# A change to a kernel

A Trainium2 kernel in raw Bass. Each change is traced through the code before it is run; then its result is given, and at the end why.

## The inputs

From the reference program:

~~~python
kernel_name = 'mk_vit_tower_d1_tok_img768_r4_5d4c5c'
~~~

The reference program's inputs, by name, type and shape:

~~~text
x: float32 [16, 3, 112, 112]
L0_tok_conv1_w: float32 [64, 3, 3, 3]
L0_tok_conv1_b: float32 [64]
L0_tok_gn1_g: float32 [64]
L0_tok_gn1_b: float32 [64]
L0_tok_rconv1_w: float32 [64, 64, 3, 3]
L0_tok_rconv1_b: float32 [64]
L0_tok_gn2_g: float32 [64]
L0_tok_gn2_b: float32 [64]
L0_tok_rconv2_w: float32 [64, 64, 3, 3]
L0_tok_rconv2_b: float32 [64]
L0_tok_proj_w: float32 [192, 64, 16, 16]
L0_tok_proj_b: float32 [192]
L0_tok_row_emb: float32 [256, 192]
L0_tok_col_emb: float32 [256, 192]
L0_attn_Wqkv: float32 [192, 576]
L0_attn_bqkv: float32 [576]
L0_attn_Wproj: float32 [192, 192]
L0_attn_bproj: float32 [192]
L0_ffn_gumbel_weights: float32 [3]
L0_ffn_n1l_g: float32 [192]
L0_ffn_n1l_b: float32 [192]
L0_ffn_n1s_g: float32 [192]
L0_ffn_n1s_b: float32 [192]
L0_ffn_w_qkv: float32 [192, 576]
L0_ffn_w_proj: float32 [192, 192]
L0_ffn_b_proj: float32 [192]
L0_ffn_n2l_g: float32 [192]
L0_ffn_n2l_b: float32 [192]
L0_ffn_n2s_g: float32 [192]
L0_ffn_n2s_b: float32 [192]
L0_ffn_w_fc1: float32 [192, 768]
L0_ffn_b_fc1: float32 [768]
L0_ffn_w_fc2: float32 [768, 192]
L0_ffn_b_fc2: float32 [192]
~~~

## The kernel

This version passes the check below. Parts that the changes do not touch are left out, as marked.

~~~python
import concourse.bass as bass
# ... lines 2 to 9 stand in the diff
ROWS = B * HP
NPAT = ROWS * HP
SL, WD = 9, 18
PAD = SL * WD
HALF = 8 * P
U = 8
Q = 4
UNITS = NPAT // U
GU = 14
GROUPS = UNITS // GU
G = GU * U
# ... lines 21 to 26 left out
TR, TP = 55, 64
DENSE = SL * P
NCH = 12
# ... lines 30 to 35 stand in the diff
MID = 48
LOW_STORES = 8
STORES = 3 + 18 + 8
MEANS_AT, CONV1_AT = 10, 13
class Chain:
    def __init__(self, eng, sem, base):
        self.eng, self.sem, self.at = eng, sem, base
    def did(self, ins):
        ins.then_inc(self.sem, 1)
# ... lines 45 to 51 stand in the diff
        def sb(name, shape, dt=F32):
# ... lines 53 to 72 stand in the diff
        w1s = sb("w1s", [KC, 128], F16)
        grp = sb("grp", [128, 128])
        par = sb("par", [128, 7])
        bn6 = [sb(f"bn6_{s}", [128, U, 6]) for s in range(2)]
# ... lines 77 to 82 left out
        gsh = [sb(f"gsh_{s}", [128, U]) for s in range(2)]
        wid = sb("wid", [128, 3, U])
        wid2 = sb("wid2", [128, U, 2])
# ... lines 86 to 99 stand in the diff
        n += 12 * 7 * PAD
        fwd, fwl, twd, twl = (b0[:, n + at:n + at + k] for at, k in ((0, 576), (576, 768), (1344, 2 * TP), (1344 + 2 * TP, TP)))
# ... lines 102 to 112 left out
        w1st32 = wst[0:KC, 2880:3008]
        xsm = g2f[0:ROWS, :, :].rearrange("p a b -> p (a b)")
# ... lines 115 to 124 stand in the diff
        s_scr, s_zero, s_padz = sem("x_stored"), sem("zero_tile"), sem("pads_zeroed")
        s_wid = sem("parameters_widened")
# ... lines 127 to 137 left out
        s_mv = sem("variance_chain")
        s_g1, s_sp1h, s_sp1 = sem("gelu1_done"), sem("split1_hi"), sem("split1_done")
# ... lines 140 to 150 stand in the diff
            with eng.Fori(0, (GROUPS - 1) // 2) as i:
# ... lines 152 to 160 left out
        def _(sp):
# ... lines 162 to 164 left out
            for dst, name in ((fd32, "fdup"), (fl32, "flow"), (td32, "tdup"), (tl32, "tband")):
                sp.dma_start(dst, a[name]).then_inc(s_wld, 16)
# ... lines 167 to 280 left out
            def load_low(i):
                sp.dma_start(b1[:, LAST[i] * E:LAST[i + 1] * E],
                             wlod.ap()[:, LAST[i] * E:LAST[i + 1] * E]).then_inc(s_wl[i], 16)
            sp.wait_ge(s_pj, GROUPS)
# ... lines 285 to 292 left out
            for e in range(2):
                sp.dma_start(tbias[:, e, :], ts[e * (E // 2):(e + 1) * (E // 2), TR - 1, :]).then_inc(s_tb, 16)
# ... lines 295 to 300 left out
            load_colour(3)
# ... lines 302 to 317 stand in the diff
            gp.memset(half_neg[:, :], -0.5).then_inc(s_cst, 1)
# ... lines 319 to 359 left out
        def _(act):
# ... lines 361 to 386 left out
            def gelu1(k, q, guard=True):
# ... lines 388 to 390 left out
                for m in range(Q):
                    ins = nc.scalar.activation(g1f[:, q * Q + m, :], c1[q][:, m * HALF:(m + 1) * HALF], ACT.Gelu,
# ... lines 393 to 405 left out
            def gelu2_at(u, q, p):
                act.wait_ge(s_sh, 2 * u + q + 5)
                act.wait_ge(s_sp2, 2 * u + q + 1)
                for m in range(Q):
                    ins = nc.scalar.activation(g2f[:, q * Q + m, :], rc[p][q][:, m * HALF:(m + 1) * HALF], ACT.Gelu,
# ... lines 411 to 443 left out
        def _(pe):
            def run(gen, count=None):
                last = None
                for k, last in enumerate(gen):
                    if count is not None and k + 1 == count:
                        break
                return last
# ... lines 451 to 477 left out
            def fold_step(i, p, first, last=False):
# ... lines 479 to 496 left out
                for k, bank in enumerate((pj[:, 0:192], pj[:, 192:384], rc[1 - p][1][:, 0:192])):
                    for m, w in enumerate((twd[:, 0:TP], twd[:, TP:2 * TP], twl)):
                        for h in range(2):
                            done = nc.tensor.matmul(bank[TP * h:TP * h + TP, :], w,
# ... lines 501 to 528 left out
            def project(b, n0, n1, whole=False):
                for n in range(n0, n1):
# ... lines 531 to 533 left out
                    tiles = ((0, 0), (64, MID))
# ... lines 535 to 547 left out
            def emit(u, q, p, g, b, first, pairs_done, s_idx=None):
# ... lines 549 to 562 left out
                done = [0, 0]
# ... lines 564 to 599 left out
            pe.sem_inc(s_pc, 2)
            pe.sem_inc(s_pj, 1)
# ... lines 602 to 611 left out
            pe.wait_ge(s_sp2, 2 * GU * GROUPS + 2)
            pe.wait_ge(s_pjr, GROUPS)
# ... lines 614 to 620 stand in the diff
            for p in range(2):
# ... lines 622 to 624 left out
            for t in (td32[:, 0:TP], td32[:, TP:2 * TP], tl32):
                v.tensor_tensor(t[:, TR - 1:TR], par[:, 0:1], par[:, 6:7], ALU.add).then_inc(s_wprep, 1)
# ... lines 627 to 629 left out
            for src, dst in doubled:
                v.tensor_scalar(dst, src, WS, None, ALU.mult).then_inc(s_wprep, 1)
            for n, (src, dst) in enumerate(doubled):
                dve.wait_ge(s_wprep, 4 + n)
                v.scalar_tensor_tensor(dst[CH:128], src[CH:128], WS, dst[CH:128], ALU.mult, ALU.subtract).then_inc(s_wprep, 1)
            for src, dst in ((fl32, fwl), (tl32, twl), (lst32, low)):
                v.tensor_scalar(dst, src, WS, None, ALU.mult).then_inc(s_wprep, 1)
            v.tensor_scalar(w1hl[:, 0, :], w1st32, WS, None, ALU.mult).then_inc(s_wprep, 1)
            dve.wait_ge(s_wprep, 13)
            v.scalar_tensor_tensor(w1hl[:, 1, :], w1st32, WS, w1hl[:, 0, :], ALU.mult, ALU.subtract).then_inc(s_wprep, 1)
            def proj_split(i, p, first):
# ... lines 641 to 646 left out
                src = stage[p].rearrange("p (r x) -> p r x", x=P * Q)
# ... lines 648 to 663 left out
            for k in range(21):
                ins = v.bn_aggr(xmv[:, k, :], x6[:, k, :])
# ... lines 666 to 685 left out
            def image_split(q):
                c, pr = q // 2, q % 2
                src = xt[:, c].rearrange("p w (r k j) -> p w r k j", k=2, j=P)[:, :, :, pr, :]
                dst = [xhl[:, 6 * h + q, :].rearrange("p (w r j) -> p w r j", w=7, r=SL)[:, :, 1:9, 1:17]
# ... lines 690 to 706 left out
            for s in range(2):
                v.tensor_scalar(wid[:, 0, s * Q:s * Q + Q], one[:, 0:Q], 0.0, par[:, 3 * s:3 * s + 1], ALU.mult, ALU.add)
                for e in range(2):
                    ins = v.tensor_scalar(wid2[:, s * Q:s * Q + Q, e], one[:, 0:Q], 0.0, par[:, 3 * s:3 * s + 1], ALU.mult, ALU.add)
# ... lines 711 to 741 left out
            def split1(k, q, p, doubled):
# ... lines 743 to 745 left out
                src = g1f[:, q * Q:q * Q + Q, :].rearrange("p g (r w) -> p g r w", w=P)
# ... lines 747 to 751 left out
            def split2(k, q, buf, slot):
                dve.wait_ge(s_sp2h, k + 1)
                src = g2f[:, q * Q:q * Q + Q, :]
# ... lines 755 to 781 left out
            def tokens(g):
# ... lines 783 to 831 left out
            for c in range(C):
                for half in range(2):
                    dve.wait_ge(s_tc[half], 32 * (c + 1))
                    for ky in range(3):
                        for kx in range(3):
# ... lines 837 to 840 left out
                            for e in range(2):
# ... lines 842 to 844 left out
                                dve.wait_ge(s_wz, n - 1)
                                v.tensor_tensor(o, o, T[:, 3 * ky + kx, off:off + 8, lo - kx + 1:hi - kx + 1],
                                                ALU.add).then_inc(s_wz, 1)
                                n += 1
                    dve.wait_ge(s_wz, n)
                    v.sem_inc(s_tcd, 1)
            dve.wait_ge(s_tb, 32)
            for e in range(2):
# ... lines 853 to 890 stand in the diff
        ve = sb("ve", [128, NT])
# ... lines 892 to 931 stand in the diff
        kb_r, sc_p, sc_r, ex, pt_p, pt_c = (sem("kblocks"), sem("scores"), sem("scores_shifted"), sem("exp"),
                                           sem("pT_psum"), sem("pT_copied"))
        y_p, y_c, yt_p, yt_c, o_p, o_c = (sem("y_psum"), sem("y_done"), sem("yT_psum"), sem("yT_copied"),
# ... lines 935 to 937 left out
        block = ctx.enter_context(nc.Block())
# ... lines 939 to 964 stand in the diff
            ld(wqkv[1][:, :, :], a["wqkv2"].rearrange("(k p) n -> p k n", k=2))
# ... lines 966 to 971 stand in the diff
            ld(w1[:, :, :], a["w1"].rearrange("(k p) n -> p k n", k=2))
            ld(b1[:, :], a["b1"])
            ld(w2[:, :, :], a["w2"].rearrange("(k p) n -> p k n", p=128))
            ld(gw[:, :], a["gw"])
            for t in range(NT):
                sp.wait_ge(m_c, t + 1)
# ... lines 978 to 984 stand in the diff
            nc.gpsimd.memset(ones[:, :], 1.0).then_inc(zer, 1)
            for i in range(2):
# ... lines 987 to 992 stand in the diff
            def kblocks(at, t):
                n = at * NT + t
                pool.wait_ge(qk_c, 8 * at + 8)
                if n >= 2:
                    pool.wait_ge(sc_p, n - 1)
                for i in range(2):
                    for k in range(2):
                        src = qkT[:, 2 + k, t * 128 + 64 * i:t * 128 + 64 * i + TI]
                        ins = nc.gpsimd.tensor_tensor(
                            kb[n % 2][:, i, k, :, :], src.unsqueeze(1).broadcast_to((HC, HT, TI)),
                            hmask[:, :].unsqueeze(2).broadcast_to((HC, HT, TI)), ALU.mult)
                ins.then_inc(kb_r, 1)
# ... lines 1005 to 1017 left out
        def _(act):
# ... lines 1019 to 1035 stand in the diff
                    act.wait_ge(ln_tp, n * NT + t + 1)
                    for k in range(2):
# ... lines 1038 to 1042 left out
            def attention(at):
                for m in range(4):
                    for hf in range(2):
                        n = 2 * m + hf
# ... lines 1047 to 1063 stand in the diff
                        for k in range(2):
                            act.wait_ge(pt_p, 2 * n + k + 1)
                            m = (4, 2)[k]
                            copy(pT[:, 4 * k:4 * k + m, :], bank[4 + k][:, 0:m * 128].rearrange("p (a b) -> p a b", a=m), pt_c)
                    if t >= 1:
                        act.wait_ge(yt_p, n)
# ... lines 1070 to 1076 stand in the diff
            attention(1)
            transposed(2, 4)
            for n, (v, j) in enumerate([(0, j) for j in range(6)] + PASSES):
                act.wait_ge(h_p, n + 1)
                nc.scalar.activation(hid[v][:, j, :], bank[LAYER1[n]][:, :], ACT.Gelu,
                                     bias=b1[:, j:j + 1], scale=1.0).then_inc(h_c, 1)
        @block.tensor
        def _(pe):
# ... lines 1085 to 1099 stand in the diff
            mm(bank[7][:, 0:E], ones[:, :], brow[:, 0, :], start=True, stop=True).then_inc(rows_p, 1)
            def xt(t):
# ... lines 1102 to 1117 stand in the diff
                    pe.wait_ge(tk_c, t - 3)
                o = bank[4 + t % 4][:, 0:E]
# ... lines 1120 to 1123 left out
                last.then_inc(tk_p, 1)
# ... lines 1125 to 1133 left out
            def attention(at, n_tc):
                w = wqkv[at]
                pe.wait_ge(ln_tc, n_tc)
                for m in range(4):
                    for hf in range(2):
                        n = 2 * m + hf
                        if n >= 4:
                            pe.wait_ge(qk_c, 8 * at + n - 3)
                        for k in range(2):
# ... lines 1143 to 1155 stand in the diff
                def scores(t):
                    n = at * NT + t
                    pe.wait_ge(kb_r, n + 1)
                    if n >= 2:
                        pe.wait_ge(sc_r, n - 1)
                    for k in range(2):
# ... lines 1162 to 1173 stand in the diff
                        pe.wait_ge(ex, n + 1)
                        for j in range(HT):
# ... lines 1176 to 1180 left out
                    if t >= 1:
                        pe.wait_ge(y_c, n)
                        if n >= 2:
                            pe.wait_ge(o_c, n - 1)
                        for k in range(2):
                            last = nc.tensor.transpose(bank[7][0:HC, k * 128:(k + 1) * 128], y[:, k * HC:(k + 1) * HC],
                                                       ident[:, :])
# ... lines 1188 to 1199 stand in the diff
                        pe.wait_ge(yt_c, n)
# ... lines 1201 to 1207 left out
            pe.wait_ge(d_wb, 16 * NWB)
            pe.wait_ge(tk_c, NT)
            for k in range(2):
                last = mm(bank[7][0:1, 0:E], vb[:, k:k + 1], wpr[0][0:HC, k, :], start=(k == 0), stop=(k == 1))
# ... lines 1212 to 1217 stand in the diff
            attention(1, 4 * NT)
# ... lines 1219 to 1229 left out
            def first_layer(n, v, j):
# ... lines 1231 to 1234 left out
                k, rows = (1, HC) if v == 1 else (0, HC if v == 2 else E // 3)
# ... lines 1236 to 1257 left out
        def _(dve):
            v = nc.vector
            count = [0]
            def link(ins):
                count[0] += 1
                ins.then_inc(dch, 1)
                dve.wait_ge(dch, count[0])
            def variance(n, t, x):
                link(v.bn_stats(st6[:, t, :], x[:, t, :]))
                link(v.bn_aggr(mv[:, t, :], st6[:, t, :]))
                v.tensor_scalar(ve[:, t:t + 1], mv[:, t, 1:2], EPS, None, ALU.add).then_inc(ln_v[n], 1)
            def normed(n, t, x, dst):
                dve.wait_ge(ln_r[n], t + 1)
                v.tensor_scalar(dst[:, t, :], x[:, t, :], mv[:, t, 0:1], rs[:, t:t + 1], ALU.subtract,
                                ALU.mult).then_inc(ln_x[n], 1)
# ... lines 1273 to 1279 stand in the diff
                dve.wait_ge(tk_c, t + 1)
                variance(0, t, h)
                if t >= 1:
                    normed(0, t - 1, h, xn)
            dve.wait_ge(zer, 5)
            dve.wait_ge(rows_p, 1)
            link(v.tensor_tensor(pos[:, 0, :], pos[:, 0, :], bank[7][:, 0:E], ALU.add))
            v.sem_inc(rows_c, 1)
            for k in range(NT // 2):
                dve.wait_ge(d_x[k], 64 + 64 * (k == NT // 2 - 1))
                tiles = embt[:, 2 * k:2 * k + 2, :]
                for m in range(2):
                    link(v.tensor_tensor(tiles, tiles, pos[:, m, :].unsqueeze(1).broadcast_to((128, 2, E)), ALU.add))
                for t in (2 * k, 2 * k + 1):
                    token(t)
            normed(0, NT - 1, h, xn)
# ... lines 1296 to 1301 stand in the diff
            for i, c in enumerate((E, E // 2, E // 3)):
                link(v.tensor_scalar(mrow[:, 0:c], mrow[:, 0:c], gw[0:1, i:i + 1], None, ALU.add))
            link(v.tensor_tensor(wpr[2][HC:HC + 1, 0, :], brow[:, 2, :], mrow[:, :], ALU.mult))
# ... lines 1305 to 1310 left out
            def attention(at, x):
                def soft(t):
                    n = at * NT + t
                    dve.wait_ge(sc_p, n + 1)
# ... lines 1315 to 1352 stand in the diff
                        dve.wait_ge(o_c, n)
                        norms(at, t - 1)
            def norms(at, t):
# ... lines 1356 to 1364 left out
                else:
                    if t < NT:
                        variance(3, t, x2)
                    if 1 <= t <= NT:
                        normed(3, t - 1, x2, xn)
                        ins = v.tensor_tensor(h[:, t - 1, :], h[:, t - 1, :], x2[:, t - 1, :], ALU.add)
# ... lines 1371 to 1378 left out
            for half in range(2):
                rows = h[:, 4 * half:4 * half + 4, :]
                ins = v.tensor_tensor(rows, rows, bank[7][:, half * E:(half + 1) * E].unsqueeze(1).broadcast_to((128, 4, E)), ALU.add)
            link(ins)
            v.sem_inc(rows_c, 1)
            for half in range(2):
                for t in range(4):
                    n = 4 * half + t
                    dve.wait_ge(m_p, n + 1)
                    v.tensor_tensor(h[:, n, :], h[:, n, :], bank[4 + t][:, 0:E], ALU.add).then_inc(m_c, 1)
def build_program(nc, a, out):
# ... lines 1390 to 1398 stand in the diff
    o["x"] = inp["x"].reshape(B, C, HP, P, HP, P).transpose(1, 0, 2, 4, 3, 5).reshape(C, ROWS, HP, P * P)
# ... lines 1400 to 1414 left out
    w1 = tokp["conv1_w"]
# ... lines 1416 to 1421 left out
    for kx in range(3):
        for c in range(C):
            for dy in range(4):
                par, up = dy % 2, dy // 2
                rows = [up * 54 + kx * 18 + 6 * k + 2 * c + par for k in range(3)]
# ... lines 1427 to 1442 left out
    at = []
# ... lines 1444 to 1447 left out
    pos = np.zeros((2, 64, 2, E), tokp["row_emb"].dtype)
# ... lines 1449 to 1483 left out
~~~

## The check

Each version is built for the chip and then run in the instruction-level simulator with its race detector on. The run must end, and the outputs must be finite and agree with the reference within bounds. A version can fail by a data race, a semaphore race, a deadlock, NaN or inf, wrong values, a read of memory that it has not written, or a refusal by the build. The simulator fills memory that was never written with NaN and refuses most reads of bytes that still belong to an earlier tile. The race detector takes semaphore waits and drains, with what follows from them, as order. Queue order serves between TensorE's matmuls and transposes, except in the row-tile case below; on another engine it does not order a compute instruction's write after an earlier compute instruction's read, whatever the distance. It also counts as data races, when nothing orders them, two engines on one PSUM bank and 32-partition quadrant, reads included; two matmuls from different row tiles of one tiling mode into one bank and quadrant; and two Pool instructions in which different Q7 cores both read or both write the same 16 partitions, the cores being counted from each operand's start partition. A wait on an engine's compute instruction covers its earlier compute instructions. Most reads of SBUF or PSUM bytes last written under another tensor's name are refused, padding included.

## Change 1, to the kernel above

~~~diff
--- before.py
+++ after.py
@@ -2,8 +2,9 @@
 from concourse import mybir
 from contextlib import ExitStack
 import itertools
+import math
 import numpy as np
-F32, F16 = mybir.dt.float32, mybir.dt.float16
+F32, F16, BF16 = mybir.dt.float32, mybir.dt.float16, mybir.dt.bfloat16
 ALU, ACT = mybir.AluOpType, mybir.ActivationFunctionType
 B, C, P, CH, E = 16, 3, 16, 64, 192
 HP = 7
@@ -30,6 +31,11 @@
 CHN = [11] * 8 + [10] * 4
 CHS = [sum(CHN[:c]) for c in range(NCH)]
 WCH = 12
+WALL = (HALF + 2 * WCH) * E
+WR = C * P * P
+MIDDLE = HALF // 2
+NT = 8
+TI = HP * HP
 LAST = (0, 8, 24, 50, 76, 102, 128)
 W_READY = 14
 HB = U * PAD + WD
@@ -45,7 +51,60 @@
         self.at = self.at + 1
     def wait(self):
         self.eng.wait_ge(self.sem, self.at)
-def build_front(nc, a, emb, xs, ts, wrd):
+class Shared:
+    def __init__(self, nc, ctx):
+        def sb(name, shape, dt=F32):
+            return ctx.enter_context(nc.sbuf_tensor("sb_" + name, shape, dt))
+        def sem(name):
+            return ctx.enter_context(nc.semaphore("h_" + name))
+        self.wa = sb("wall_arena", [128, WALL + 4 * G * HALF], F16)
+        self.f32q = sb("f32q", [128, U * DENSE])
+        self.g2f = sb("g2f", [128, U, HALF])
+        self.tok = sb("tok", [128, E])
+        self.two = [ctx.enter_context(nc.psum_tensor(n, [128, 1024], F32)) for n in ("rc0", "rc1", "c1", "pj_st")]
+        self.bank = [self.two[i // 2][:, 512 * (i % 2):512 * (i % 2) + 512] for i in range(8)]
+        self.wr = [self.f32q[0:E // 2, 0:WR + 1],
+                   self.g2f[0:E // 2, :, :].rearrange("p a b -> p (a b)")[:, 0:WR + 1]]
+        self.top = {"whi": 0, "whi_end": MIDDLE * E, "b1": WALL, "b1_end": WALL + MIDDLE * E, "b0": WALL + 2 * G * HALF}
+        self.xst = self.take("whi", 128, NT, WR)
+        self.embt = self.take("b1", 128, NT, E)
+        self.ident = self.take("b1", 128, 128)
+        self.pos = self.take("b1", 128, 2, E)
+        self.pjb = self.take("b1", 1, E)
+        self.brow = self.take("b1", 1, 4, E)
+        self.brow2 = self.take("b1", 1, 2, E)
+        self.d_w, self.d_id = sem("weights"), sem("identity")
+        self.d_x = [sem(f"tokens{k}") for k in range(NT // 2)]
+        self.s_emb, self.xt_p = sem("emb_stored"), sem("xT_psum")
+    def take(self, region, parts, *shape):
+        n = math.prod(shape)
+        at = self.top[region]
+        self.top[region] = at + 2 * n
+        view = self.wa[0:parts, at:at + 2 * n].bitcast(F32)
+        if len(shape) == 2:
+            view = view.rearrange("p (a b) -> p a b", a=shape[0])
+        if len(shape) == 3:
+            view = view.rearrange("p (a b c) -> p a b c", a=shape[0], b=shape[1])
+        return view
+def tile_loads(k, src):
+    width = src.shape[1]
+    for i in range(2):
+        n = 2 - (k == NT // 2 - 1 and i == 1)
+        yield (slice(64 * i, 64 * i + 64), slice(2 * k, 2 * k + n),
+               bass.AP(tensor=src.tensor, offset=(4 * k + i) * TI * width,
+                       ap=[[width, 64], [2 * TI * width, n], [1, width]]))
+    if k == NT // 2 - 1:
+        yield slice(64, 64 + TI), NT - 1, src[NPAT - TI:NPAT, :]
+        yield slice(64 + TI, 128), NT - 1, src[0:64 - TI, :]
+def patch_transposes(nc, sh, t):
+    for k in range(2):
+        for j in range((4, 2)[k]):
+            m = 4 * k + j
+            last = nc.tensor.transpose(sh.bank[2 * (t % 2) + k][:, j * 128:(j + 1) * 128],
+                                       sh.xst[:, t, m * 128:(m + 1) * 128], sh.ident[:, :])
+        last.then_inc(sh.xt_p, 1)
+        yield k
+def build_front(nc, a, emb, xs, ts, sh):
     scr = nc.dram_tensor("x_planes", (18, PLANE), F16)
     wlod = nc.dram_tensor("w_lo", (128, HALF * E), F16)
     with ExitStack() as ctx:
@@ -53,20 +112,17 @@
             return ctx.enter_context(nc.sbuf_tensor("sb_" + name, shape, dt))
         def sem(name):
             return ctx.enter_context(nc.semaphore(name))
-        WALL = (HALF + 2 * WCH) * E
         TOT = WALL + 4 * G * HALF
-        wa = sb("wall_arena", [128, TOT], F16)
+        wa, f32q, g2f, tok, s_emb = sh.wa, sh.f32q, sh.g2f, sh.tok, sh.s_emb
         wall = wa[:, 0:WALL]
         b1, b0 = wa[:, WALL:WALL + 2 * G * HALF], wa[:, WALL + 2 * G * HALF:TOT]
         whi = wall[:, 0:HALF * E].rearrange("p (n e) -> p n e", e=E)
         wlo = wall[:, HALF * E:WALL].rearrange("p (b n e) -> p b n e", b=2, e=E)
         g2 = [b[:, :].rearrange("p (h g n) -> p h g n", h=2, g=G) for b in (b0, b1)]
-        f32q = sb("f32q", [128, U * DENSE])
         g1f = f32q[:, 0:U * HALF].rearrange("p (g n) -> p g n", g=U)
         acts = [sb(f"acts_{i}", [128, 3, HB], F16) for i in range(2)]
         hfull = sb("hst", [128, U * PAD], F16)
         hst = [hfull[:, q * Q * PAD:(q + 1) * Q * PAD] for q in range(2)]
-        g2f = sb("g2f", [128, U, HALF])
         im = [sb(f"im_{i}", [KC, U * PAD], F16) for i in range(2)]
         rwd = sb("rwd", [128, 9, CH], F16)
         rwl = sb("rwl", [128, 12, CH], F16)
@@ -86,14 +142,12 @@
         zeros = sb("zeros", [128, U])
         half_neg = sb("half_neg", [128, U])
         half_pos = sb("half_pos", [128, 21])
-        tok = sb("tok", [128, E])
         COL = 9 * DENSE
         spare = (b1[:, HALF * E:HALF * E + 2 * COL], wall[:, HALF * E:HALF * E + 2 * COL])
         tc_ = [[t.bitcast(F32)[0:E // 2].rearrange("p (t s x) -> p t s x", t=9, x=P) for t in pair_]
                for pair_ in ([x[:, :, :].rearrange("p a b -> p (a b)")[:, 0:2 * COL] for x in acts], spare)]
         tbias = b1[0:E // 2, HALF * E + 2 * COL:HALF * E + 2 * COL + 4 * DENSE].bitcast(F32).rearrange("p (e n) -> p e n", e=2)
-        WR = C * P * P
-        wr = [f32q[0:E // 2, 0:WR + 1], g2f[0:E // 2, :, :].rearrange("p a b -> p (a b)")[:, 0:WR + 1]]
+        wr = sh.wr
         n = 2 * C * 7 * 256
         xt = b0[0:ROWS, 0:n].bitcast(F32).rearrange("p (c w n) -> p c w n", c=C, w=7)
         xhl = b0[0:ROWS, n:n + 12 * 7 * PAD].rearrange("p (q n) -> p q n", q=12)
@@ -115,10 +169,8 @@
         x6 = xsm[:, 0:126].rearrange("p (k n) -> p k n", n=6)
         xmv = xsm[:, 126:168].rearrange("p (k n) -> p k n", n=2)
         xsd = xsm[:, 168:231].rearrange("p (k n) -> p k n", k=3)
-        rc = [[ctx.enter_context(nc.psum_tensor(f"rc{i}{q}", [128, 512], F32)) for q in range(2)] for i in range(2)]
-        c1 = [ctx.enter_context(nc.psum_tensor(f"c1_{q}", [128, 512], F32)) for q in range(2)]
-        pj = ctx.enter_context(nc.psum_tensor("pj", [128, 512], F32))
-        st = ctx.enter_context(nc.psum_tensor("st", [128, 512], F32))
+        rc = [[sh.bank[2 * i + q] for q in range(2)] for i in range(2)]
+        c1, pj, st = sh.bank[4:6], sh.bank[6], sh.bank[7]
         s_wld, s_xld, s_wprep, s_w1s = sem("weights_loaded"), sem("x_loaded"), sem("weights_prepared"), sem("w1_placed")
         s_cst, s_xvar, s_xstd, s_xz, s_xhl, s_xch = (sem("constants"), sem("x_var"), sem("x_std"), sem("x_zeroed"),
                                                sem("x_split"), sem("x_chain"))
@@ -140,11 +192,12 @@
         s_rowz = sem("first_rows_zeroed")
         s_dup = [[sem(f"hi_doubled{p}{q}") for q in range(2)] for p in range(2)]
         s_g2, s_sp2h, s_sp2 = sem("gelu2_done"), sem("split2_hi"), sem("split2_done")
-        s_pc, s_pj, s_pjr, s_emb = sem("chunk_used"), sem("projected"), sem("tokens_out"), sem("emb_stored")
+        s_pc, s_pj, s_pjr = sem("chunk_used"), sem("projected"), sem("tokens_out")
+        s_half = sem("projection_past_middle")
         s_tkh = sem("tokens_high_part")
         s_tc, s_tb = [sem(f"fold_colour{i}") for i in range(2)], sem("fold_bias")
         s_wl = [sem(f"w_low_piece{i}") for i in range(len(LAST) - 1)]
-        s_tcd, s_wz, s_wr = sem("colour_summed"), sem("wr_sums"), sem("wr_stored")
+        s_tcd, s_wz = sem("colour_summed"), sem("wr_sums")
         block = ctx.enter_context(nc.Block())
         def over_groups(eng, group):
             group(0, 0, True)
@@ -302,16 +355,27 @@
             load_low(5)
             load_colour(4)
             load_colour(5)
-            sp.wait_ge(s_tcd, 2 * C + 1)
-            for e in range(2):
-                sp.dma_start(wrd[e * (E // 2):(e + 1) * (E // 2), :], wr[e]).then_inc(s_wr, 16)
+            def load_tiles(k, dst, src):
+                for parts, tiles, rows in tile_loads(k, src):
+                    sp.dma_start(dst[parts, tiles, :], rows).then_inc(sh.d_x[k], 16)
+            sp.wait_ge(s_half, 1)
+            sp.wait_ge(s_emb, 32 * GROUPS)
+            sp.dma_start(sh.ident, a["ident"]).then_inc(sh.d_id, 16)
+            load_tiles(0, sh.xst, xs)
+            load_tiles(0, sh.embt, emb)
+            load_tiles(1, sh.xst, xs)
+            for dst, src in ((sh.pos, a["pos"]), (sh.pjb, a["proj_b"]), (sh.brow[:, 1:3, :], a["brow"]),
+                             (sh.brow2[:, 0, :], a["b2"])):
+                sp.dma_start(dst, src).then_inc(sh.d_w, 16)
+            load_tiles(1, sh.embt, emb)
+            load_tiles(2, sh.xst, xs)
             sp.wait_ge(s_pjr, GROUPS + 1)
             store_tokens((GROUPS - 1) * G)
-            sp.wait_ge(s_emb, 32 * GROUPS + 32)
+            load_tiles(3, sh.xst, xs)
+            load_tiles(2, sh.embt, emb)
             for q in range(2):
                 sp.wait_ge(s_dup[0][q], 64 * (UNITS // 2 + 1))
             sp.wait_ge(s_im[0], 32 * (UNITS // 2 + 2))
-            sp.wait_ge(s_wr, 32)
         @block.gpsimd
         def _(pool):
             gp = nc.gpsimd
@@ -614,7 +678,13 @@
             for i in range(len(LAST) - 1):
                 pe.wait_ge(s_wl[i], 16)
                 last = run(project(0, LAST[i], LAST[i + 1], True))
+                if LAST[i] < MIDDLE <= LAST[i + 1]:
+                    last.then_inc(s_half, 1)
             last.then_inc(s_pj, 1)
+            pe.wait_ge(sh.d_id, 16)
+            pe.wait_ge(sh.d_x[0], 64 * 2)
+            for t in range(2):
+                run(patch_transposes(nc, sh, t))
         @block.vector
         def _(dve):
             v = nc.vector
@@ -853,38 +923,34 @@
                 ins = v.tensor_reduce(wr[e][:, WR:WR + 1], tbias[:, e, :], mybir.AxisListType.X, ALU.add)
             ins.then_inc(s_tcd, 1)
             tokens(GROUPS - 1)
-NT = 8
-TI = HP * HP
 NH, HS = 12, 16
 HID = 4 * E
 HC = E // 2
 HT = NH // 2
 NTOK = NT * 128
 LOWEST = float(np.finfo(np.float32).min)
-def build_tail(nc, a, emb, xs, wrd, out):
+def build_tail(nc, a, emb, sh, out):
     with ExitStack() as ctx:
         def sb(name, shape, dt=F32):
             return ctx.enter_context(nc.sbuf_tensor("tl_" + name, shape, dt))
         def sem(name):
             return ctx.enter_context(nc.semaphore("t_" + name))
-        ident = sb("ident", [128, 128])
+        ident, pos, pjb, brow, brow2, embt, xst = sh.ident, sh.pos, sh.pjb, sh.brow, sh.brow2, sh.embt, sh.xst
+        wr, two, bank = sh.wr, sh.two, sh.bank
+        d_w, d_x, xt_p = sh.d_w, sh.d_x, sh.xt_p
         ones = sb("ones", [1, 128])
         khalf = sb("khalf", [128, NT])
         hmask = sb("hmask", [HC, HT])
         causal = sb("causal", [128, TI])
-        pos = sb("pos", [128, 2, E])
-        big = sb("big", [128, 10240 + 2 * NT * E])
-        wr = sb("wr", [HC, 2, C * P * P + 1])
-        wrT = sb("wrT", [128, 6, E])
-        brow = sb("brow", [1, 4, E])
-        brow2 = sb("brow2", [1, 2, E])
+        mask16 = sb("mask16", [128, TI], BF16)
+        ident16 = sb("ident16", [128, 128], BF16)
+        VW = 2 * HS + 2
+        big = sh.take("b0", 128, 10240 + 2 * NT * HT * VW)
+        wrT = sh.take("whi_end", 128, 6, E)
+        xsT = [sh.take("whi_end", 128, 6, 128) for i in range(2)]
+        h = sh.take("whi_end", 128, NT, E)
+        xn = sh.take("whi_end", 128, NT, E)
         mrow = sb("mrow", [1, E])
-        pjb = sb("pjb", [1, E])
-        embt = sb("embt", [128, NT, E])
-        xst = sb("xst", [128, NT, C * P * P])
-        xsT = [sb(f"xsT{i}", [128, 6, 128]) for i in range(2)]
-        h = sb("h", [128, NT, E])
-        xn = sb("xn", [128, NT, E])
         x2 = xst[:, :, 0:E]
         st6 = sb("st6", [128, NT, 6])
         mv = sb("mv", [128, NT, 2])
@@ -892,40 +958,38 @@
         rs = sb("rs", [128, NT])
         xT = sb("xT", [HC, 2, NTOK])
         qkT = big[0:HC, 6144:6144 + 4 * NTOK].rearrange("p (m n) -> p m n", m=4)
-        vt = big[:, 10240:10240 + 2 * NT * E].rearrange("p (i j n) -> p i j n", j=HT, n=2 * HS)
+        vt = big[:, 10240:10240 + 2 * NT * HT * VW].rearrange("p (i j n) -> p i j n", j=HT, n=VW)
         kb = [sb(f"kb{i}", [HC, 2, 2, HT, TI]) for i in range(2)]
-        pr = [sb(f"pr{i}", [128, NH, 64]) for i in range(2)]
+        pr = [sh.take("b1_end", 128, NH, 64) for i in range(2)]
         mx = [sb(f"mx{i}", [128, NH]) for i in range(2)]
-        sm = [sb(f"sm{i}", [128, NH]) for i in range(2)]
         ri = [sb(f"ri{i}", [128, NH]) for i in range(2)]
         pT = sb("pT", [128, HT, 128])
         y = sb("y", [128, E])
         yT = sb("yT", [HC + 1, 2, 128])
-        wqkv = [sb(f"wqkv{i}", [HC, 2, 3 * E]) for i in range(2)]
+        wqkv = [sh.take("b1", HC, 2, 3 * E) for i in range(2)]
         wpr = [sb(f"wpr{i}", [HC + 1, 2, E]) for i in range(3)]
         qb = sb("qb", [HC, 4])
         vb = sb("vb", [HC, 2])
         lnp = sb("lnp", [HC, 2, 8])
-        w1 = sb("w1", [HC, 2, HID])
+        w1 = sh.take("b1_end", HC, 2, HID)
         b1 = sb("b1", [128, 6])
-        w2 = sb("w2", [128, 6, E])
-        w2v = sb("w2v", [128, 3, 6, E])
+        w2 = sh.take("b1_end", 128, 6, E)
+        w2v = sh.take("b1_end", 128, 3, 6, E)
         gw = sb("gw", [128, 3])
         hid = [big[:, i * 3072:(i + 1) * 3072].rearrange("p (j n) -> p j n", j=6) for i in range(4)]
         LAYER1 = [j % 4 for j in range(6)] + [2, 3, 0] * 2 + [1, 2, 3] * 2 + [0, 1, 2, 3, 0, 1]
         BANK_FREE = [max([m + 1 for m in range(n) if LAYER1[m] == LAYER1[n]], default=0) for n in range(24)]
         PASSES = [(v, j) for js in ((0, 1, 2), (3, 4, 5)) for v in (2, 1) for j in js] + [(3, j) for j in range(6)]
-        bank = [ctx.enter_context(nc.psum_tensor(f"bank{i}", [128, 512], F32)) for i in range(8)]
-        d_w, d_wb, d_tl, d_out = sem("weights"), sem("weights_of_branches"), sem("residual_weights"), sem("out")
-        d_x = [sem(f"tokens{k}") for k in range(NT // 2)]
+        d_wb, d_out = sem("weights_of_branches"), sem("out")
         zer = sem("zeroed")
         dch, pch = sem("dve_chain"), sem("pool_chain")
         wprep = sem("wprep")
         wrt_p, wrt_c = sem("wrT_psum"), sem("wrT_copied")
         AX = mybir.AxisListType
-        xt_p, xt_c, tk_p, tk_c = sem("xT_psum"), sem("xT_copied"), sem("tok_psum"), sem("tok_done")
+        xt_c, tk_p, tk_c = sem("xT_copied"), sem("tok_psum"), sem("tok_done")
         ln_v, ln_r, ln_x = ([sem(f"{n}{k}") for k in range(4)] for n in ("ln_var", "ln_rstd", "ln_x"))
         ln_tp, ln_tc = sem("ln_t_psum"), sem("ln_t_copied")
+        msk = sem("mask_narrowed")
         vz, prp = sem("values_zeroed"), sem("gated_weights")
         vbp, vbd = sem("value_bias_psum"), sem("value_bias_added")
         qk_p, qk_c, v_p, v_c = sem("qk_psum"), sem("qk_copied"), sem("v_psum"), sem("v_copied")
@@ -939,26 +1003,7 @@
         @block.sync
         def _(sp):
             def ld(dst, src):
-                sp.dma_start(dst, src).then_inc(done, 16)
-            done = d_w
-            sp.dma_start(wr[:, :, :], wrd.rearrange("(e p) n -> p e n", e=2)).then_inc(d_tl, 16)
-            ld(ident[:, :], a["ident"])
-            ld(pos[:, :, :], a["pos"])
-            ld(pjb[:, :], a["proj_b"])
-            ld(brow[:, 1:3, :], a["brow"])
-            ld(brow2[:, 0, :], a["b2"])
-            for k in range(NT // 2):
-                for i in range(2):
-                    for dst, src in ((xst, xs), (embt, emb)):
-                        width = src.shape[1]
-                        n = 2 - (k == NT // 2 - 1 and i == 1)
-                        sp.dma_start(dst[64 * i:64 * i + 64, 2 * k:2 * k + n, :],
-                                     bass.AP(tensor=src.tensor, offset=(4 * k + i) * TI * width,
-                                             ap=[[width, 64], [2 * TI * width, n], [1, width]])).then_inc(d_x[k], 16)
-            for dst, src in ((xst, xs), (embt, emb)):
-                sp.dma_start(dst[64:64 + TI, NT - 1, :], src[NPAT - TI:NPAT, :]).then_inc(d_x[NT // 2 - 1], 16)
-                sp.dma_start(dst[64 + TI:128, NT - 1, :], src[0:64 - TI, :]).then_inc(d_x[NT // 2 - 1], 16)
-            done = d_wb
+                sp.dma_start(dst, src).then_inc(d_wb, 16)
             ld(hmask[:, :], a["hmask"])
             ld(causal[:, :], a["causal"])
             ld(wqkv[0][:, :, :], a["wqkv1"].rearrange("(k p) n -> p k n", k=2))
@@ -966,6 +1011,9 @@
             ld(wpr[0][0:HC, :, :], a["wproj1"].rearrange("(k p) n -> p k n", k=2))
             ld(wpr[1][0:HC, :, :], a["wproj2"].rearrange("(k p) n -> p k n", k=2))
             ld(wpr[1][HC:HC + 1, 0, :], a["brow"][:, 1, :])
+            sp.wait_ge(sh.s_emb, 32 * GROUPS + 32)
+            for parts, tiles, rows in tile_loads(NT // 2 - 1, emb):
+                sp.dma_start(embt[parts, tiles, :], rows).then_inc(d_x[NT // 2 - 1], 16)
             ld(qb[:, :], a["qkb"])
             ld(vb[:, :], a["vb"])
             ld(lnp[:, :, :], a["lnp"])
@@ -978,7 +1026,7 @@
                 for i in range(2):
                     sp.dma_start(out[2 * t + i], h[64 * i:64 * i + TI, t, :]).then_inc(d_out, 16)
             sp.wait_ge(d_out, 16 * 2 * NT)
-        NW, NWB = 5, 14
+        NW, NWB = 4, 14
         @block.gpsimd
         def _(pool):
             nc.gpsimd.memset(khalf[:, :], -0.5).then_inc(zer, 1)
@@ -987,6 +1035,10 @@
                 nc.gpsimd.memset(pr[i][:, :, :], 0.0).then_inc(zer, 1)
             pool.wait_ge(zer, 5)
             nc.gpsimd.memset(vt[:, :, :, :], 0.0).then_inc(vz, 1)
+            for e in range(2):
+                pool.wait_ge(vz, e + 1)
+                nc.gpsimd.memset(vt[64 * e:64 * e + 64, :, :, 2 * HS + e:2 * HS + e + 1], 1.0).then_inc(vz, 1)
+            pool.wait_ge(vz, 3)
             def rstd(n, t):
                 pool.wait_ge(ln_v[n], t + 1)
                 nc.gpsimd.tensor_tensor(rs[:, t:t + 1], ve[:, t:t + 1], khalf[:, 0:1], ALU.pow).then_inc(ln_r[n], 1)
@@ -1019,17 +1071,21 @@
             act.wait_ge(d_w, 16 * NW)
             def copy(dst, src, done, **kw):
                 nc.scalar.activation(dst, src, ACT.Identity if kw else ACT.Copy, **kw).then_inc(done, 1)
-            for k in range(3):
-                act.wait_ge(wrt_p, k + 1)
-                for j in range(2):
-                    copy(wrT[:, 2 * k + j, :], bank[k][:, j * E:(j + 1) * E], wrt_c)
-            for t in range(NT):
+            def patches(t):
                 for k in range(2):
                     act.wait_ge(xt_p, 2 * t + k + 1)
                     n = (4, 2)[k]
                     if t >= 2 and k == 0:
                         act.wait_ge(tk_p, t - 1)
                     copy(xsT[t % 2][:, 4 * k:4 * k + n, :], bank[2 * (t % 2) + k][:, 0:n * 128].rearrange("p (a b) -> p a b", b=128), xt_c)
+            for t in range(2):
+                patches(t)
+            for k in range(3):
+                act.wait_ge(wrt_p, k + 1)
+                for j in range(2):
+                    copy(wrT[:, 2 * k + j, :], bank[4 + k][:, j * E:(j + 1) * E], wrt_c)
+            for t in range(2, NT):
+                patches(t)
             act.wait_ge(d_wb, 16 * NWB)
             def transposed(n, g=None):
                 for t in range(NT):
@@ -1047,17 +1103,23 @@
                         act.wait_ge(qk_p, 8 * at + n + 1)
                         kw = dict(bias=qb[:, m:m + 1], scale=1.0) if at == 0 else {}
                         copy(qkT[:, m, 512 * hf:512 * hf + 512], bank[4 + n % 4][0:HC, :], qk_c, **kw)
-                for i in range(NT):
+                def value(i):
                     act.wait_ge(v_p, NT * at + i + 1)
-                    src = bank[i % 4][:, 0:E].rearrange("p (a j n) -> p a j n", a=2, j=HT)
+                    src = bank[4 + i % 4][:, 0:E].rearrange("p (a j n) -> p a j n", a=2, j=HT)
                     for e in range(2):
                         copy(vt[64 * e:64 * e + 64, 2 * i:2 * i + 2, :, HS * e:HS * e + HS], src[64 * e:64 * e + 64], v_c)
                 def exp(t):
                     n = at * NT + t
                     act.wait_ge(sc_r, n + 1)
                     nc.scalar.activation(pr[n % 2][:, :, 0:TI], pr[n % 2][:, :, 0:TI], ACT.Exp).then_inc(ex, 1)
+                for i in range(4):
+                    value(i)
                 exp(0)
+                value(4)
+                value(5)
                 exp(1)
+                value(6)
+                value(7)
                 for t in range(NT + 1):
                     n = at * NT + t
                     if t < NT:
@@ -1070,7 +1132,7 @@
                         copy(yT[0:HC, :, :], bank[7][0:HC, 0:256].rearrange("p (a b) -> p a b", a=2), yt_c)
                     if t + 2 < NT:
                         exp(t + 2)
-            act.wait_ge(vz, 1)
+            act.wait_ge(vz, 3)
             transposed(0)
             attention(0)
             transposed(1, 0)
@@ -1085,15 +1147,14 @@
             mm = nc.tensor.matmul
             pe.wait_ge(d_w, 16 * NW)
             pe.wait_ge(zer, 5)
-            pe.wait_ge(d_tl, 16)
             for k in range(3):
                 for j in range(2):
                     for e in range(2):
-                        last = nc.tensor.transpose(bank[k][:, j * E + e * HC:j * E + (e + 1) * HC],
-                                                   wr[:, e, (2 * k + j) * 128:(2 * k + j + 1) * 128], ident[0:HC, 0:HC])
+                        last = nc.tensor.transpose(bank[4 + k][:, j * E + e * HC:j * E + (e + 1) * HC],
+                                                   wr[e][:, (2 * k + j) * 128:(2 * k + j + 1) * 128], ident[0:HC, 0:HC])
                 last.then_inc(wrt_p, 1)
             for e in range(2):
-                last = nc.tensor.transpose(bank[3][0:1, e * HC:(e + 1) * HC], wr[:, e, C * P * P:], ident[0:HC, 0:HC])
+                last = nc.tensor.transpose(bank[7][0:1, e * HC:(e + 1) * HC], wr[e][:, WR:], ident[0:HC, 0:HC])
             last.then_inc(wrt_p, 1)
             pe.wait_ge(wrt_c, 6)
             pe.wait_ge(wprep, 1)
@@ -1102,16 +1163,11 @@
                 if t % 2 == 0:
                     pe.wait_ge(d_x[t // 2], 64 + 64 * (t == NT - 2))
                 for k in range(2):
-                    if t >= 2:
-                        pe.wait_ge(xt_c, 2 * (t - 2) + k + 1)
-                    for j in range((4, 2)[k]):
-                        m = 4 * k + j
-                        last = nc.tensor.transpose(bank[2 * (t % 2) + k][:, j * 128:(j + 1) * 128],
-                                                   xst[:, t, m * 128:(m + 1) * 128], ident[:, :])
-                    last.then_inc(xt_p, 1)
-            xt(0)
+                    pe.wait_ge(xt_c, 2 * (t - 2) + k + 1)
+                for _ in patch_transposes(nc, sh, t):
+                    pass
             for t in range(NT):
-                if t + 1 < NT:
+                if 2 <= t + 1 < NT:
                     xt(t + 1)
                 pe.wait_ge(xt_c, 2 * t + 2)
                 if t >= 4:
@@ -1143,13 +1199,15 @@
                             last = mm(bank[4 + n % 4][0:HC, :], w[:, k, m * HC:(m + 1) * HC],
                                       xT[:, k, 512 * hf:512 * hf + 512], start=(k == 0), stop=(k == 1))
                         last.then_inc(qk_p, 1)
-                for i in range(NT):
-                    if i >= 4:
+                def value(i):
+                    if i < 4:
+                        pe.wait_ge(qk_c, 8 * at + 5 + i)
+                    else:
                         pe.wait_ge(v_c, 2 * (NT * at + i - 3))
                     for m in range(2):
                         for k in range(2):
                             for e in range(2):
-                                last = mm(bank[i % 4][64 * e:64 * e + 64, m * HC:(m + 1) * HC],
+                                last = mm(bank[4 + i % 4][64 * e:64 * e + 64, m * HC:(m + 1) * HC],
                                           xT[:, k, i * 128 + 64 * m:i * 128 + 64 * m + 64],
                                           w[:, k, 2 * E + e * HC:2 * E + (e + 1) * HC], start=(k == 0), stop=(k == 1))
                     last.then_inc(v_p, 1)
@@ -1162,12 +1220,19 @@
                         for i in range(2):
                             last = mm(bank[2 * (n % 2) + k][64 * i:64 * i + 64, 0:HT * TI],
                                       qkT[:, k, t * 128 + 64 * i:t * 128 + 64 * i + 64],
-                                      kb[n % 2][:, i, k, :, :].rearrange("p a b -> p (a b)"), start=True, stop=True)
+                                      kb[n % 2][:, i, k, :, :].rearrange("p a b -> p (a b)"), start=True, stop=(at == 1))
+                        if at == 0:
+                            last = mm(bank[2 * (n % 2) + k][:, 0:HT * TI], ident16[:, :],
+                                      mask16[:, :].unsqueeze(1).broadcast_to((128, HT, TI)), start=False, stop=True)
                     last.then_inc(sc_p, 1)
+                for i in range(4):
+                    value(i)
                 pe.wait_ge(qk_c, 8 * at + 8)
-                pe.wait_ge(v_c, 2 * NT * (at + 1))
                 scores(0)
                 scores(1)
+                for i in range(4, NT):
+                    value(i)
+                pe.wait_ge(v_c, 2 * (NT * at + 6))
                 for t in range(NT + 1):
                     n = at * NT + t
                     if t < NT:
@@ -1188,12 +1253,14 @@
                         last.then_inc(yt_p, 1)
                     if t + 2 < NT:
                         scores(t + 2)
+                    if t == 0:
+                        pe.wait_ge(v_c, 2 * NT * (at + 1))
                     if t < NT:
                         for j in range(HT):
                             if j % 4 == 0:
                                 pe.wait_ge(pt_c, 2 * n + j // 4 + 1)
                             for i in range(2):
-                                last = mm(bank[6][64 * i:64 * i + 64, j * 2 * HS:(j + 1) * 2 * HS],
+                                last = mm(bank[6][64 * i:64 * i + 64, j * VW:(j + 1) * VW],
                                           pT[:, j, 64 * i:64 * i + 64], vt[:, 2 * t + i, j, :], start=True, stop=True)
                         last.then_inc(y_p, 1)
                     if t >= 1:
@@ -1212,6 +1279,7 @@
             last.then_inc(vbp, 1)
             transposed(0, 0)
             pe.wait_ge(vbd, 1)
+            pe.wait_ge(msk, 2)
             attention(0, 2 * NT)
             transposed(1, 2)
             pe.wait_ge(prp, 1)
@@ -1273,7 +1341,7 @@
             v.memset(yT[HC:HC + 1, :, :], 1.0).then_inc(zer, 1)
             dve.wait_ge(d_w, 16 * NW)
             dve.wait_ge(wrt_p, 4)
-            v.tensor_tensor(brow[:, 0, :], bank[3][0:1, 0:E], pjb[:, :], ALU.add).then_inc(wprep, 1)
+            v.tensor_tensor(brow[:, 0, :], bank[7][0:1, 0:E], pjb[:, :], ALU.add).then_inc(wprep, 1)
             def token(t):
                 dve.wait_ge(tk_p, t + 1)
                 v.tensor_tensor(h[:, t, :], bank[4 + t % 4][:, 0:E], embt[:, t, :], ALU.add).then_inc(tk_c, 1)
@@ -1296,6 +1364,8 @@
             dve.wait_ge(d_wb, 16 * NWB)
             dve.wait_ge(vbp, 1)
             v.tensor_tensor(wpr[0][HC:HC + 1, 0, :], brow[:, 1, :], bank[7][0:1, 0:E], ALU.add).then_inc(vbd, 1)
+            v.tensor_scalar(mask16[:, :], causal[:, :], -2.0 ** 127, None, ALU.max).then_inc(msk, 1)
+            v.tensor_copy(ident16[:, :], ident[:, :]).then_inc(msk, 1)
             for i in range(3):
                 v.tensor_scalar(w2v[:, i, :, :], w2[:, :, :], gw[:, i:i + 1], None, ALU.mult)
             link(v.memset(mrow[:, :], 0.0))
@@ -1315,38 +1385,26 @@
                     if n >= 2:
                         dve.wait_ge(pt_p, 2 * (n - 1))
                     p, m = pr[n % 2], mx[n % 2]
-                    src = [bank[2 * (n % 2) + k][:, 0:HT * TI].rearrange("p (a b) -> p a b", a=HT) for k in range(2)]
-                    heads = [slice(HT * k, HT * k + HT) for k in range(2)]
-                    if at == 0:
-                        for k in range(2):
-                            ins = v.tensor_tensor(p[:, heads[k], 0:TI], src[k],
-                                                  causal[:, :].unsqueeze(1).broadcast_to((128, HT, TI)), ALU.add)
-                        link(ins)
-                        src = [p[:, heads[k], 0:TI] for k in range(2)]
-                    for k in range(2):
-                        ins = v.tensor_reduce(m[:, heads[k]], src[k], AX.X, ALU.max)
-                    link(ins)
-                    for k in range(2):
-                        ins = v.tensor_tensor(p[:, heads[k], 0:TI], src[k],
-                                              m[:, heads[k]].unsqueeze(2).broadcast_to((128, HT, TI)), ALU.subtract)
-                    ins.then_inc(sc_r, 1)
+                    src = two[n % 2][:, :].rearrange("p (k n) -> p k n", k=2)[:, :, 0:HT * TI]
+                    src = src.rearrange("p k (a b) -> p k a b", a=HT)
+                    dst = p[:, :, :].rearrange("p (k a) b -> p k a b", k=2)[:, :, :, 0:TI]
+                    m = m[:, :].rearrange("p (k a) -> p k a", k=2)
+                    link(v.tensor_reduce(m, src, AX.X, ALU.max))
+                    v.tensor_tensor(dst, src, m.unsqueeze(3).broadcast_to((128, 2, HT, TI)), ALU.subtract).then_inc(sc_r, 1)
                 soft(0)
                 soft(1)
                 for t in range(NT + 1):
                     n = at * NT + t
-                    if t < NT:
-                        dve.wait_ge(ex, n + 1)
-                        link(v.tensor_reduce(sm[n % 2][:, :], pr[n % 2][:, :, 0:TI], AX.X, ALU.add))
-                        v.reciprocal(ri[n % 2][:, :], sm[n % 2][:, :]).then_inc(dch, 1)
-                        count[0] += 1
                     if t + 2 < NT:
                         soft(t + 2)
                     if t < NT:
                         dve.wait_ge(y_p, n + 1)
-                        dve.wait_ge(dch, count[0])
-                        v.tensor_tensor(y[:, :].rearrange("p (a b) -> p a b", a=NH),
-                                        bank[6][:, 0:E].rearrange("p (a b) -> p a b", a=NH),
-                                        ri[n % 2][:, :].unsqueeze(2).broadcast_to((128, NH, HS)), ALU.mult).then_inc(y_c, 1)
+                        o = bank[6][:, 0:HT * VW].rearrange("p (j n) -> p j n", j=HT)
+                        r = ri[n % 2][:, :].rearrange("p (j e) -> p j e", j=HT)
+                        link(v.reciprocal(r, o[:, :, 2 * HS:VW]))
+                        v.tensor_tensor(y[:, :].rearrange("p (j e n) -> p j e n", j=HT, e=2),
+                                        o[:, :, 0:2 * HS].rearrange("p j (e n) -> p j e n", e=2),
+                                        r.unsqueeze(3).broadcast_to((128, HT, 2, HS)), ALU.mult).then_inc(y_c, 1)
                     if t >= 1:
                         dve.wait_ge(o_p, n)
                         v.tensor_tensor(x[:, t - 1, :], x[:, t - 1, :], bank[7][:, 256:256 + E], ALU.add).then_inc(o_c, 1)
@@ -1390,9 +1448,10 @@
     emb = nc.dram_tensor("scratch_emb", (NPAT, E), F32).ap()
     xs = nc.dram_tensor("scratch_x", (NPAT, C * P * P), F32).ap()
     ts = nc.dram_tensor("scratch_fold", (E, TR, SL * P), F32).ap()
-    wrd = nc.dram_tensor("scratch_residual", (E, C * P * P + 1), F32).ap()
-    build_front(nc, a, emb, xs, ts, wrd)
-    build_tail(nc, a, emb, xs, wrd, out)
+    with ExitStack() as ctx:
+        sh = Shared(nc, ctx)
+        build_front(nc, a, emb, xs, ts, sh)
+        build_tail(nc, a, emb, sh, out)
 def layout(inp):
     o = {}
     tokp = {k[7:]: v for k, v in inp.items() if k.startswith("L0_tok_")}
~~~

### Trace

1. The diff, hunk by hunk.
- Constants: `BF16` and `MIDDLE` are new, `WALL` and `WR` become module-level, and `NT` and `TI` move up.
- `Shared`: owns the arena, `f32q`, `g2f`, `tok`, four two-bank PSUM tensors, the views made by `take`, and semaphores `d_w`, `d_id`, `d_x[0..3]`, `s_emb`, `xt_p`.
- `tile_loads` and `patch_transposes`: generators for the loads of `xst`/`embt` and for transposes into banks 0 to 3.
- Front: uses the shared buffers, and `s_wr` with the `wrd` round trip is gone. `s_half` is added. SP loads `ident`, token tiles and small rows, and PE transposes tiles 0 and 1.
- Tail memory: `big`, `wrT`, `xsT`, `h`, `xn`, `pr`, `wqkv`, `w1`, `w2`, `w2v` move into the arena. `VW` is 34; `mask16` and `ident16` are new and `sm` is gone.
- Tail SP: its loads are only the `d_wb` loads and the last emb tiles; `NW` 5 to 4.
- Tail Pool: ones columns in `vt`, `vz` to 3.
- Tail ACT and PE: `wrT` through banks 4 to 6, values through banks 4 to 7 interleaved with scores and exp, mask by matmul.
- Tail DVE: `soft` over two banks, row sums taken from the product.

2. Does the arena hold the views? E = 192, HALF = 128, G = 112, so WALL = 152*192 = 29184, each half arena is 28672 elements and MIDDLE*E = 12288. `whi`: `xst` takes 2*8*768 = 12288, exactly up to `whi_end`. `whi_end`: 2304 + 3072 + 3072 + 3072 = 11520, ending at 23808, below 29184. `b1`: 3072 + 256 + 768 + 384 + 1536 + 768 = 6784, plus two `wqkv` of 2304 gives 11392, below 12288. `b1_end`: 3072 + 3072 + 2304 + 6912 = 15360, ending at 27648, below 28672. `b0`: 2*(10240 + 3264) = 27008, below 28672. No view overlaps another.

3. Does the tail's SBUF fit? Shared: 173056 + 4608 + 4096 + 768 = 182528 bytes. Tail, in declaration order: 512 + 32 + 24 + 196 + 98 + 256 + 768 + 192 + 64 + 32 + 32 = 2206; `xT` 8192, `kb` 9408, `mx` and `ri` 192, `pT` 3072, `y` 768, `yT` 1024, `wpr` 4608, and `qb`, `vb`, `lnp`, `b1`, `gw` 124. That is 29594, so 212122 in all. The Trainium skill's SBUF page gives about 208 KiB usable on trn2, which is 212992. Rounding each small tensor to 32 bytes gives 212320, still under. The front moves existing buffers and adds none.

4. May SP overwrite `whi` and `b1` while the last projection runs? `LAST[i] < MIDDLE <= LAST[i + 1]` holds at i = 3 (50, 76), so `s_half` comes after n = 0..75. `xst` covers n = 0..63 of `whi`, and the front's part of `b1` covers 6784/192, under 36 pieces. The later pieces 76..127 lie above both. The last group is 6, projected with `project(0, ...)`, so its activations are in `b0`. Closed by `sp.wait_ge(s_half, 1)`.

5. Are the rows of `emb` stored before they are read? `sp.wait_ge(s_emb, 32 * GROUPS)` precedes the loads, with the final total 32*GROUPS + 32 as before. The last store starts at row 672. The loads for k = 2 end at row 441 + 98 + 64 = 603 exclusive, clear of it. The emb loads for k = 3 are in the tail behind `sp.wait_ge(sh.s_emb, 32 * GROUPS + 32)`. The store of `xs` is in lines left out.

6. What does `d_x` reach? The increment is `sp.dma_start(dst[parts, tiles, :], rows).then_inc(sh.d_x[k], 16)`, one for each tuple that `tile_loads` yields. For k = 0 the loop `for i in range(2)` yields once at i = 0 and once at i = 1; `if k == NT // 2 - 1` is false, since 0 is not 3. So `load_tiles(0, sh.xst, xs)` adds 32 and `load_tiles(0, sh.embt, emb)` adds 32: d_x[0] ends at 64. For k = 1 and k = 2 it is also 64. For k = 3, xst yields 4 (64) in the front and emb yields 4 (64) in the tail: 128.

7. What waits on it? The tail's PE and DVE use `64 + 64 * (last tile pair)`, so 64, 64, 64, 128, which agree. The front's new PE wait is `pe.wait_ge(sh.d_x[0], 64 * 2)`, that is 128. Could another increment lift d_x[0]? The front calls `load_tiles` with k = 0 exactly twice. The tail's only increment is of `d_x[NT // 2 - 1]`, index 3, and comes after the front's block. The semaphore is created in `Shared`, in this diff, so no left-out line of the old front can name it. The largest value of d_x[0] is 64, and the wait for 128 never passes.

8. What follows? PE stops before `patch_transposes` for t = 0, at the end of its front program. SP, DVE and ACT can finish their front parts, since `s_pj` was incremented earlier, but PE never leaves the front block. The tail's PE would never issue `wrt_p`, so ACT's tail waits on it could not be met either. This holds on every schedule.

9. The remaining places, briefly. `d_w` gets pos, proj_b, brow and b2: 4 loads, equal to `NW = 4`. `ident` has its own `d_id`, waited on by PE before use. `xst` and `wr` in the tail keep the names of their writers. The residual transposes move to banks 4 to 7 because banks 0 to 3 hold the first patches, and ACT copies from `bank[4 + k]`, in agreement.

10. Attention. The mask product is bf16 on both sides and has `start=False` on banks whose two row halves were just written with `start=True`. By the Trainium skill's PSUM page those bits are then set, so it adds. -2**127 is finite in bf16. `value` 0..3 waits for `qk_c` 5 to 8, which free banks 4 to 7, and value i >= 4 waits for the two copies of value i - 4. `ones` columns: `vt` offset 32 + e is written on its half's 64 partitions, so the sum columns land as j, e; `VW * 6` = 204 fits the bank. No second fault shows here.

11. Weighing. Build-time checks, the arena and the space sum close. The first thing met is the front's PE wait for 128 on a semaphore that only reaches 64. It is certain and lies before any tail work. The forecast is a hang.

Verdict before the run: it deadlocks (chance of passing: 3 in 100).

### Result

The version deadlocked.

~~~text
DeadlockException: Deadlock detected!
simulate(): machine quiescent with 29 timeline(s) still parked — deadlock:
  core 0 I-10698: parked on SemWait { wait: SyncWait { sync_type: semaphore, id: 97, ant_name: Some("barrier_Pool_Activation_PE_DVE_SP_release"), wait_mode: sem_ge_imm, wait_value: Some(1), wait_reg: None }, receive_overhead_ns: 4 }
  core 0 I-10702: parked on SemWait { wait: SyncWait { sync_type: semaphore, id: 97, ant_name: Some("barrier_Pool_Activation_PE_DVE_SP_release"), wait_mode: sem_ge_imm, wait_value: Some(1), wait_reg: None }, receive_overhead_ns: 11 }
  core 0 I-10704: parked on SemWait { wait: SyncWait { sync_type: semaphore, id: 97, ant_name: Some("barrier_Pool_Activation_PE_DVE_SP_release"), wait_mode: sem_ge_imm, wait_value: Some(1), wait_reg: None }, receive_overhead_ns: 0 }
  core 0 I-10706: parked on SemWait { wait: SyncWait { sync_type: semaphore, id: 96, ant_name: Some("barrier_Pool_Activation_PE_DVE_SP_gather"), wait_mode: sem_ge_imm, wait_value: Some(4), wait_reg: None }, receive_overhead_ns: 8 }
  core 0 I-8563: parked on SemWait { wait: SyncWait { sync_type: semaphore, id: 102, ant_name: Some("h_tokens0"), wait_mode: sem_ge_imm, wait_value: Some(128), wait_reg: None }, receive_overhead_ns: 29 }
[cut]
~~~

## Trying a fix

Steps 6 to 8 of the trace found this fault. The printed line of the message for I-8563 is parked on `h_tokens0`, which is `sh.d_x[0]`, with wait value 128. The four loads of pair 0 bring it only to 64. The other printed lines are barrier waits behind it; the message is cut.

~~~diff
--- before.py
+++ after.py
@@ -683,5 +683,5 @@
             last.then_inc(s_pj, 1)
             pe.wait_ge(sh.d_id, 16)
-            pe.wait_ge(sh.d_x[0], 64 * 2)
+            pe.wait_ge(sh.d_x[0], 64)
             for t in range(2):
                 run(patch_transposes(nc, sh, t))
~~~

The wait for 64 equals the full total of the two `xst` and two `embt` loads of pair 0, so it passes only once tiles 0 and 1 have landed whole, and it matches the tail's own count for that pair. No memory or semaphore is added. The remaining risk is a second fault in the new overlap of buffers or in the attention that the hang hid; steps 2 to 5, 9 and 10 found none. Chance of passing: 90 in 100.

The patched version passed the check.

The run confirms that the front's PE passes at 64 and that no fault the simulator finds lay behind the hang; the patched version was not run on a chip. The patch cures the fault and keeps the whole change. It keeps more order than the transposes need: on the shared `sh.d_x[0]`, PE still waits for the `embt` rows, which it does not read. A lower count on that shared semaphore would not be safe, because increments of the `embt` loads could fill it before the `xst` rows have landed. The printed waits show no second place to mend.

## Why change 1 failed

The rule comes from the code: a `wait_ge` passes only if the increments that can run reach its value. Before the change, the tail's PE took its first patches behind `pe.wait_ge(d_x[t // 2], 64 + 64 * (t == NT - 2))`, which asks for 128 only at the last pair. A chip would be harmed too (not run): the Trainium skill's debugging page lists unsatisfiable semaphore waits as a usual cause of hangs.

The trace in hindsight. Steps 6 and 7 decided it. Step 7 has one side error: "The tail's PE and DVE use" the values "64, 64, 64, 128". Only DVE waits on all four. The tail's PE calls `xt` for t = 2 to 7, so it waits on `d_x[1]` to `d_x[3]` for 64, 64 and 128. The verdict does not depend on this. Step 8's claim that SP, DVE and ACT finish the front rested partly on left-out lines; the barrier waits in the message fit it. The arena sums in step 2, the space sum in step 3 and the attention checks in step 10 recount correctly. The patched version differs from the failing one in a single wait, so its pass supports these steps as far as one simulated check can.

To carry over. When a wait is added on a semaphore that several DMA loads share, sum the increments that can run without that wait and compare the total with the waited value. Where a generator makes the loads, as here, count the tuples it yields for that exact index, multiply by 16 and sum over the calls, treating a special index such as the last one separately.
